# A change to a kernel

A Trainium2 kernel in raw Bass. Each change is traced through the code before it is run; then its result is given, and at the end why.

## The inputs

From the reference program:

~~~python
kernel_name = 'mk_audio_tower_d1_tok_audfeat4096_r4_b67b80'
~~~

The reference program's inputs, by name, type and shape:

~~~text
x: float32 [32, 256, 256]
L0_tok_W_proj: float32 [1024, 1024]
L0_tok_b_proj: float32 [1024]
L0_tok_ln_g: float32 [1024]
L0_tok_ln_b: float32 [1024]
L0_tok_W_wgen: float32 [1024, 40]
L0_tok_b_wgen: float32 [40]
L0_tok_W_ff: float32 [1024, 1024]
L0_tok_b_ff: float32 [1024]
L0_attn_w_qkv: float32 [1536, 1024]
L0_attn_b_qkv: float32 [1536]
L0_attn_w_o: float32 [1024, 512]
L0_attn_b_o: float32 [1024]
L0_ffn_up: float32 [16, 64, 256]
L0_ffn_down: float32 [16, 256, 64]
L0_ffn_perm: int32 [1024]
~~~

## The kernel

This version passes the check below. Parts that the changes do not touch are left out, as marked.

~~~python
import concourse.bass as bass
from concourse import mybir
from contextlib import ExitStack
BATCH, FRAMES, CHANNELS, STRIDE = 32, 256, 256, 4
SEQ = FRAMES // STRIDE
D = CHANNELS * STRIDE
TOKENS = BATCH * SEQ
P = 128
KB = D // P
N = 512
CH = TOKENS // N
TILES = N // P
TAPS, CONV_HEADS = 5, 8
LOGITS = TAPS * CONV_HEADS
PART = 512
HEAD = 64
PAIRS = PART // P
FF_HEADS, FF_IN, FF_MID = 16, 64, 256
FFB = 2 * FF_MID // P
# ... lines 20 to 25 left out
UNITS = TILES * CONV_HEADS
def audio_tower(nc, x_t, w_proj, w_ff, w_gen, w_qkv_t, w_o_t, up, down, vecs, b_gen, perm, *outs):
# ... lines 28 to 31 left out
    vals_s = nc.dram_tensor("vals_s", [CH, P, PAIRS * N], F32, kind="Internal").ap()
    h2_s = [nc.dram_tensor(f"h2_s{c}", [D, N], F32, kind="Internal").ap() for c in range(CH)]
    stat_s = nc.dram_tensor("stat_s", [2 * CH, 2, N], F32, kind="Internal").ap()
    band_s = nc.dram_tensor("band_s", [UNITS * BAND], F32, kind="Internal").ap()
    ctx = ExitStack()
    with ctx:
        base = (nc.sbuf_base + 63) // 64 * 64
        def place(name, shape, dt, at):
            return nc.alloc_sbuf_tensor_at(name, shape, dt, offset=base + at)
        def sem(name):
            return ctx.enter_context(nc.semaphore(name))
        KIB = 1024
        R1, R2, CONST = 0, 64 * KIB, 128 * KIB
        STAGE = CONST + 7 * KIB
        LNT = STAGE + 8 * KIB
        E = LNT + 10 * KIB
        ident = place("ident", [P, P], F32, CONST)
# ... lines 49 to 56 left out
        maskf = place("maskf", [P, P], F32, LNT)
# ... lines 58 to 66 left out
        wg_raw = place("wg_raw", [P, KB, LOGITS], F32, LNT + 6 * KIB)
        acc = place("acc", [P, N], F32, LNT)
        sq = place("sq", [P, 2, N], F32, LNT + 2 * KIB)
        vacc = place("vacc", [P, N], F32, LNT + 6 * KIB)
        rstd = place("rstd", [P, N], F32, LNT + 8 * KIB)
# ... lines 72 to 103 left out
        wk_h = place("wk_h", [P, KB, PART], F32R, R1 + 32 * KIB)
        wk_l = place("wk_l", [P, KB, PART], F32R, R1 + 48 * KIB)
        wv_h = place("wv_h", [P, KB, PART], F32R, R2)
        wv_l = place("wv_l", [P, KB, PART], F32R, R2 + 16 * KIB)
        wq_h = place("wq_h", [P, KB, PART], F32R, R2 + 32 * KIB)
        wq_l = place("wq_l", [P, KB, PART], F32R, R2 + 48 * KIB)
        xc_h = place("xc_h", [P, KB, N], F32R, E)
        xc_l = place("xc_l", [P, KB, N], F32R, E + 16 * KIB)
        qk_h = place("qk_h", [P, 2, N], F32R, E + 32 * KIB)
        qk_l = place("qk_l", [P, 2, N], F32R, E + 36 * KIB)
        pr = place("pr", [P, 2, N], F32, E + 40 * KIB)
        pt_h = place("pt_h", [P, 2, N], F32R, E + 44 * KIB)
        pt_l = place("pt_l", [P, 2, N], F32R, E + 48 * KIB)
        vo = place("vo", [P, N], F32, E + 52 * KIB)
        wo_h = place("wo_h", [P, PAIRS, D], F32R, R2)
        wo_l = place("wo_l", [P, PAIRS, D], F32R, R2 + 16 * KIB)
# ... lines 120 to 125 stand in the diff
        dn_h = place("dn_h", [P, KB * FFB, P], F32R, R1 + 32 * KIB)
        dn_l = place("dn_l", [P, KB * FFB, P], F32R, R1 + 48 * KIB)
        gt = place("gt", [P, FFB, N], F32, R2)
        g_h = place("g_h", [P, FFB, N], F32R, R2 + 8 * KIB)
        g_l = place("g_l", [P, FFB, N], F32R, R1)
        hg = place("hg", [P, 2 * KB, N], F32, R2 + 16 * KIB)
        dd = place("dd", [P, KB, N], F32, R2 + 48 * KIB)
        xd_h = place("xd_h", [P, KB, N], F32R, E)
        xd_l = place("xd_l", [P, KB, N], F32R, E + 16 * KIB)
        mtd = place("mtd", [P, N], F32, E + 48 * KIB)
        rtd = place("rtd", [P, N], F32, E + 50 * KIB)
        bank = [ctx.enter_context(nc.psum_tensor(f"bank{i}", [P, N], F32)) for i in range(8)]
        LN_BANK = 6
        const_ld = sem("const_ld")
        masks_ok = sem("masks_ok")
# ... lines 141 to 162 left out
        c_ld, xc_sc, xc_hi, xc_lo, xc_used = (sem(s) for s in ("c_ld", "xc_sc", "xc_hi", "xc_lo", "xc_used"))
        v_mm, v_hi, v_lo, qk_mm, qk_hi, qk_lo = (
            sem(s) for s in ("v_mm", "v_hi", "v_lo", "qk_mm", "qk_hi", "qk_lo"))
        s_mm, s_masked, s_max, s_sub, s_exp, s_sum, s_rec, s_norm = (
            sem(s) for s in ("s_mm", "s_masked", "s_max", "s_sub", "s_exp", "s_sum", "s_rec", "s_norm"))
        pt_mm, pt_hi, pt_lo, pv_mm, vo_ev, vo_st = (
            sem(s) for s in ("pt_mm", "pt_hi", "pt_lo", "pv_mm", "vo_ev", "vo_st"))
        vs_ld, vs_hi, vs_lo, vs_used, o_mm, o_ev = (
            sem(s) for s in ("vs_ld", "vs_hi", "vs_lo", "vs_used", "o_mm", "o_ev"))
# ... lines 172 to 177 left out
        def since(e, s, c, per, k):
            if isinstance(c, int):
                if c * per + k > 0:
                    e.wait_ge(s, c * per + k)
            else:
                e.wait_ge(s, c * per + k)
# ... lines 184 to 188 left out
        def released(e, c, k, blocks, used, done):
            if k < blocks - 1:
                since(e, used, c, blocks - 1, k + 1)
            else:
                since(e, done, c, 8, 8)
        def weight_units():
            units = []
            for half in range(2):
                for k in range(KB):
                    cols = slice(half * N, half * N + N)
                    units.append((w_proj[k * P:(k + 1) * P, cols], wp_h[:, k, cols], wp_l[:, k, cols], "v"))
            for half in range(2):
                for k in range(KB):
                    cols = slice(half * N, half * N + N)
                    units.append((w_ff[k * P:(k + 1) * P, cols], wf_h[:, k, cols], wf_l[:, k, cols], "g"))
# ... lines 204 to 209 left out
            for half in range(2):
                for k in range(PAIRS):
                    cols = slice(half * N, half * N + N)
                    units.append((w_o_t[k * P:(k + 1) * P, cols], wo_h[:, k, cols], wo_l[:, k, cols], "g"))
            for k in range(0, KB, 2):
                src = up[2 * k:2 * k + 4].rearrange("(a s) d m -> (s d) a m", s=2)
                units.append((src, up_h[:, k:k + 2, :], up_l[:, k:k + 2, :], "g"))
            for head in range(0, FF_HEADS, 4):
                src = down[head:head + 4].rearrange("h (b p) d -> p h b d", p=P)
                sl = slice(2 * head, 2 * head + 8)
                units.append((src, dn_h[:, sl, :], dn_l[:, sl, :], "g"))
            return units
        units = weight_units()
        U_PROJ, U_FF, U_V, U_QK, U_O, U_UP, U_DN, U_END = 0, 16, 32, 40, 56, 64, 68, 72
# ... lines 224 to 229 left out
        def unit_load(e, u):
            if u >= 4:
                who = 0 if units[u - 4][3] == "v" else 1
                e.wait_ge((w_lo_v, w_lo_g)[who], lo_before[who][u - 3])
            src = units[u][0]
            if u >= U_DN:
                for i in range(4):
                    e.dma_start(stage[:, u % 4, i * P:(i + 1) * P].rearrange("p (b d) -> p b d", b=2),
                                src[:, i]).then_inc(stage_ld[u % 4], 16)
            else:
                dst = stage[:, u % 4, :]
                if u >= U_UP:
                    for i in range(2):
                        for s in range(2):
                            e.dma_start(stage[64 * s:64 * s + 64, u % 4, i * FF_MID:(i + 1) * FF_MID],
                                        up[4 * (u - U_UP) + 2 * i + s]).then_inc(stage_ld[u % 4], 16)
                else:
                    e.dma_start(dst, src).then_inc(stage_ld[u % 4], 16)
# ... lines 248 to 262 left out
        def unit_hi(act, u):
            act.wait_ge(stage_ld[u % 4], slot_count(u))
            for i, (st, h, _) in enumerate(unit_views(u)):
                ins = act.activation(h, st, ACT.Copy)
            ins.then_inc(w_hi, 1)
        def unit_lo(e, u):
# ... lines 269 to 271 left out
            for i, (st, h, l) in enumerate(unit_views(u)):
                ins = e.tensor_tensor(l, st, h.bitcast(F32), ALU.subtract)
# ... lines 274 to 288 left out
        def ln_center_dve(v, L, k, src, dst):
            if k == 0:
                since(v, ln_mean, L, 1, 1)
            v.tensor_tensor(dst, src, bank[LN_BANK][:, :], ALU.subtract).then_inc(ln_d, 1)
# ... lines 293 to 321 left out
        def stat_copy_act(act, L, S):
# ... lines 323 to 325 left out
            act.activation(mean_t[:, :], bank[LN_BANK][:, :], ACT.Copy).then_inc(st_copied, 1)
        def stat_center_dve(v, L, S, k, src):
# ... lines 328 to 331 left out
            v.tensor_tensor(sq[:, k % 2, :], src, mean_t[:, :], ALU.subtract).then_inc(ln_d, 1)
# ... lines 333 to 338 left out
        def stat_var_pe(pe, L, S, b=LN_BANK):
# ... lines 340 to 350 left out
        def _(sp):
            for k in range(KB):
                unit_load(sp, U_PROJ + k)
# ... lines 354 to 358 left out
            for k in range(KB):
                unit_load(sp, U_PROJ + KB + k)
            sp.wait_ge(zero_ok, 1)
            sp.dma_start(band_s.rearrange("(p n) -> p n", p=P), zero[:, :]).then_inc(band_zeroed, 16)
            for u in range(U_FF, U_FF + 4):
                unit_load(sp, u)
# ... lines 365 to 401 left out
            def band_load(n):
# ... lines 403 to 407 left out
                src = band_s.rearrange("(u n) -> u n", u=UNITS)[:, TAPS - 1:TAPS - 1 + P * P]
                dst = band0 if n == 0 else band
                sp.dma_start(dst[:, :, :], src.rearrange("u (t n) -> t u n", t=P)).then_inc(band_ld, 16)
# ... lines 411 to 425 left out
            for u in range(U_FF + 4, U_V):
                unit_load(sp, u)
# ... lines 428 to 443 left out
            for c in range(CH):
# ... lines 445 to 447 left out
                    b_load(c + 2)
                if c == CH - 1:
                    for u in range(U_V, U_V + 4):
                        unit_load(sp, u)
                for m in range(KB):
                    if m == 2 and c + 1 < CH:
                        band_skew(c + 1)
                        band_load(c + 1)
                    ff_store(c, m)
                    if m == 5 and c == CH - 2:
                        sp.wait_ge(band_ld, 16 * CH)
                        c_load(0)
                    if m + 2 < KB:
                        res_load(c, m + 2)
            for u in range(U_V + 4, U_O):
# ... lines 463 to 473 stand in the diff
                elif c == 1:
                    sp.wait_ge(pv_mm, 8 * CH)
                else:
                    sp.wait_ge(ln_d, 8 * (2 * CH + c - 1))
                for g in range(2):
                    if c >= 2:
                        sp.wait_ge(o_st[c % 2][g], 16 * (c // 2))
                    sp.dma_start(h2[c % 2][:, 4 * g:4 * g + 4, :], h1_s[c, :, g * 4 * N:(g + 1) * 4 * N])\
                      .then_inc(o_ld[c % 2][g], 16)
            def vo_store(c, m):
                sp.wait_ge(vo_ev, 8 * c + 2 * m + 2)
                sp.dma_start(vals_s[c, :, m * N:(m + 1) * N], vo[:, :]).then_inc(vo_st, 16)
            c_load(1)
            for c in range(CH):
# ... lines 488 to 501 stand in the diff
            h2_load(1)
            def d_stat_load(n):
                sp.wait_ge(st_st, 32 * (CH + n + 1))
                if n > 0:
                    sp.wait_ge(xd_sc, 8 * n)
                sp.dma_start(mtd[:, :], stat_s[CH + n, 0].partition_broadcast(P)).then_inc(d_ld, 16)
                sp.dma_start(rtd[:, :], stat_s[CH + n, 1].partition_broadcast(P)).then_inc(d_ld, 16)
            for c in range(CH):
                if c + 1 < CH:
                    vs_load(c + 1)
                if c > 0:
                    stat_store(CH + c - 1, 0)
                for g in range(2):
                    sp.wait_ge(o_ev, 8 * c + 4 * g + 4)
                    sp.dma_start(h2_s[c][g * 4 * P:(g + 1) * 4 * P, :].rearrange("(k p) n -> p k n", p=P),
# ... lines 517 to 530 left out
        def _(g):
            for t, value in ((ident, 0.0), (mean_w, 1.0 / D), (eps, EPS), (valid, 1.0), (maskf, 1.0), (negs, OTHER)):
                g.memset(t[:, :], value).then_inc(masks_ok, 1)
            g.wait_ge(masks_ok, 6)
            g.affine_select(out=ident[:, :], in_=ident[:, :], compare_op=ALU.not_equal, fill=1.0, base=0,
# ... lines 536 to 549 left out
            def a_sum(c, ks):
                for k in ks:
# ... lines 552 to 582 left out
            for u in range(U_V, U_O):
                if units[u][3] == "g":
                    unit_lo(g, u)
            with g.Fori(1, CH) as n:
# ... lines 587 to 589 left out
                for k in range(KB):
                    g.tensor_tensor(dc[:, k, :], dc[:, k, :], rstd[:, :], ALU.mult).then_inc(xc_sc, 1)
            g.wait_ge(v_mm, 4 * CH)
            for u in range(U_O, U_UP):
# ... lines 594 to 604 left out
            def gather(n):
                for half in range(2):
                    g.wait_ge(o_st[n % 2][half], 16 * (n // 2 + 1))
                if n == 1:
                    g.wait_ge(o_mm, 8 * CH)
# ... lines 610 to 636 left out
        def _(act):
            act.dma_start(wg_raw[:, :, :], w_gen.rearrange("(k p) n -> p k n", p=P)).then_inc(wg_ok, 16)
            def a_high(c, k):
                since(act, a_ld[k], c, 16, 16)
                released(act, c - 1, k, KB, a_used, a_mm)
                act.activation(xa_h[:, k, :], xs[:, k, :], ACT.Copy).then_inc(a_hi, 1)
            for k in range(KB):
                unit_hi(act, U_PROJ + k)
                a_high(0, k)
            for k in range(KB):
                unit_hi(act, U_PROJ + KB + k)
            act.wait_ge(wg_ok, 16)
            act.activation(wg_h[:, :, :], wg_raw[:, :, :], ACT.Copy).then_inc(wg_ok, 1)
# ... lines 650 to 674 left out
            def y_base(n, k):
# ... lines 676 to 678 left out
                src, dst = (db0, yb0) if isinstance(n, int) and n == 0 else (db, yb)
                act.activation(dst[:, k, :], src[:, k, :], ACT.Identity,
                               bias=vec[:, LN_B + k:LN_B + k + 1]).then_inc(y_b, 1)
            def y_high(n, k):
                since(act, yr_used, n, 8, k - 1)
                src = db0 if isinstance(n, int) and n == 0 else db
                act.activation(yr_h[:, k % 2, :], src[:, k, :], ACT.Identity,
                               bias=vec[:, LN_B + k:LN_B + k + 1]).then_inc(yr_hi, 1)
            def gate_logits(n):
                since(act, yr_used, n, 8, 8)
                since(act, lgt_mm, n - 1, 1, 1)
                act.activation(lg[:, :], bank[7][0:LOGITS, :], ACT.Copy).then_inc(lg_ev, 1)
# ... lines 691 to 693 left out
            def turn_evac(n, h):
                since(act, yt_mm, n, 8, h + 1)
                since(act, cv_mm, n, 8, h - 1)
                act.activation(yt_h[:, h % 2, :], bank[YT_BANK + h % 2][:, :], ACT.Copy).then_inc(yt_hi, 1)
                since(act, at_mm, n, 8, h + 1)
                act.activation(ar_h[:, h % 2, :], bank[AT_BANK + h % 2][:, :], ACT.Copy).then_inc(ar_hi, 1)
            def conv_high(n, h):
                since(act, cv_mm, n, 8, h + 1)
                act.activation(cv_h[:, h, :], bank[CV_BANK + h % 2][:, :], ACT.Copy).then_inc(cv_hi, 1)
# ... lines 703 to 725 left out
            for u in range(U_FF, U_FF + 4):
                unit_hi(act, u)
# ... lines 728 to 737 left out
            for u in range(U_FF + 4, U_FF + 8):
                unit_hi(act, u)
# ... lines 740 to 743 left out
            def c_std(n):
                if isinstance(n, int) and n == 0:
                    last = lambda e: e.wait_ge(st_st, 32 * CH)
                else:
                    last = lambda e: since(e, xc_sc, n - 1, 8, 8)
                ln_std_act(act, n + CH, last)
            def xc_high(n, k):
                since(act, xc_sc, n, 8, k + 1)
                released(act, n - 1, k, KB, xc_used, qk_mm)
                act.activation(xc_h[:, k, :], dc[:, k, :], ACT.Copy).then_inc(xc_hi, 1)
            def b_step(c, ahead):
                first = isinstance(c, int) and c == 0
                for k in range(KB if ahead else 0):
                    y_base(c + 1, k)
                    y_high(c + 1, k)
                    if first:
                        unit_hi(act, U_FF + 8 + k)
# ... lines 761 to 780 left out
                    if h == CONV_HEADS:
                        ff_relu(c, 6)
                    if ahead and h > 0:
                        conv_high(c + 1, h - 1)
                ff_relu(c, 7)
            chunks(act, 0, CH - 1, lambda c: b_step(c, True))
            b_step(CH - 1, False)
            def c_softmax_exp(c, m):
                for j in range(2):
                    since(act, s_sub, c, 8, 2 * m + j + 1)
                    act.activation(pr[:, j, :], pr[:, j, :], ACT.Exp).then_inc(s_exp, 1)
            def c_qk(c, m):
                for i, b0 in ((0, B_Q), (1, B_K)):
                    since(act, qk_mm, c, 8, 2 * m + i + 1)
                    if i == 0:
# ... lines 796 to 806 stand in the diff
                    since(act, pv_mm, c, 8, 2 * m + j + 1)
                    if j == 0:
                        since(act, vo_st, c, 64, 16 * m)
                    act.activation(vo[rowsj, :], bank[7][rowsj, :], ACT.Identity,
                                   bias=vec[rowsj, B_V + m:B_V + m + 1]).then_inc(vo_ev, 1)
            for u in range(U_V, U_V + 16):
                unit_hi(act, u)
            def c_values(c, ts):
                for t in ts:
# ... lines 816 to 821 stand in the diff
            c_qk(0, 0)
            def c_step(c, ahead):
                later = not (isinstance(c, int) and c == 0)
                c_softmax_exp(c, 0)
                if later:
                    c_vals(c - 1, PAIRS - 1)
                    c_values(c, range(TILES))
                if ahead:
                    c_squares(c + 1)
                c_qk(c, 1)
                c_pt(c, 0)
                c_softmax_exp(c, 1)
# ... lines 834 to 845 stand in the diff
                    for k in range(KB):
                        xc_high(c + 1, k)
# ... lines 848 to 853 stand in the diff
                if ahead:
                    c_qk(c + 1, 0)
# ... lines 856 to 873 stand in the diff
            def xd_high(n, k):
                since(act, xd_sc, n, 8, k + 1)
                since(act, up_mm, n - 1, 32, 4 * k + 4)
                act.activation(xd_h[:, k, :], dd[:, k, :], ACT.Copy).then_inc(xd_hi, 1)
            for c in range(CH):
                if c > 0:
                    L = 2 * CH + c - 1
                    if c == 1:
                        act.wait_ge(vo_st, 64 * CH)
                    stat_copy_act(act, L, CH + c - 1)
                    for k in range(KB):
                        stat_square_act(act, L, k)
                if c + 1 < CH:
                    vs_high(c + 1, range(PAIRS - 1))
                if c > 0:
                    stat_std_act(act, L, VAR_BANK)
                if c + 1 < CH:
                    vs_high(c + 1, [PAIRS - 1])
# ... lines 892 to 895 left out
            def gelus(c, a):
                for i in range(FFB):
# ... lines 898 to 902 left out
                    act.activation(g_h[:, i, :], gt[:, i, :], ACT.Copy).then_inc(g_hi, 1)
# ... lines 904 to 921 left out
        def _(v):
            def a_low(c, k):
                since(v, a_hi, c, 8, k + 1)
                v.tensor_tensor(xa_l[:, k, :], xs[:, k, :], xa_h[:, k, :].bitcast(F32),
                                ALU.subtract).then_inc(a_lo, 1)
# ... lines 927 to 932 left out
            v.tensor_tensor(wg_l[:, :, :], wg_raw[:, :, :], wg_h[:, :, :].bitcast(F32), ALU.subtract).then_inc(wg_ok, 1)
# ... lines 934 to 943 left out
            def y_center(n, k):
# ... lines 945 to 947 left out
                v.tensor_tensor(t[:, k, :], t[:, k, :], mt[:, :], ALU.subtract).then_inc(y_cent, 1)
# ... lines 949 to 953 left out
            def y_prep(n, ks=range(KB)):
                for k in ks:
                    y_center(n, k)
                for k in ks:
                    y_scale(n, k)
            def y_low(n, k):
                since(v, y_b, n, 8, k + 1)
                since(v, yr_hi, n, 8, k + 1)
                src = yb0 if isinstance(n, int) and n == 0 else yb
                v.tensor_tensor(yr_l[:, k % 2, :], src[:, k, :], yr_h[:, k % 2, :].bitcast(F32),
                                ALU.subtract).then_inc(yr_lo, 1)
            def gates(n):
# ... lines 966 to 975 left out
                v.tensor_tensor(lg5[:, :, :], lg5[:, :, :], mx5[:, :].unsqueeze(2).to_broadcast(per),
                                ALU.subtract).then_inc(sm5, 1)
# ... lines 978 to 986 left out
            def turn_low(n, h):
                since(v, yt_hi, n, 8, h + 1)
                v.tensor_tensor(yt_l[:, h % 2, :], bank[YT_BANK + h % 2][:, :],
                                yt_h[:, h % 2, :].bitcast(F32), ALU.subtract).then_inc(yt_lo, 1)
                since(v, ar_hi, n, 8, h + 1)
                v.tensor_tensor(ar_l[:, h % 2, :], bank[AT_BANK + h % 2][:, :],
                                ar_h[:, h % 2, :].bitcast(F32), ALU.subtract).then_inc(ar_lo, 1)
            def conv_low(n, h):
                since(v, cv_hi, n, 8, h + 1)
                v.tensor_tensor(cv_l[:, h, :], bank[CV_BANK + h % 2][:, :],
                                cv_h[:, h, :].bitcast(F32), ALU.subtract).then_inc(cv_lo, 1)
# ... lines 998 to 1034 left out
            def c_scale_first():
                ln_rstd_dve(v, CH)
                v.wait_ge(ln_sq, 8 * CH + 8)
                for k in range(KB):
                    v.tensor_tensor(dc[:, k, :], dc[:, k, :], rstd[:, :], ALU.mult).then_inc(xc_sc, 1)
            def xc_low(n, k):
                since(v, xc_hi, n, 8, k + 1)
                since(v, xc_sc, n, 8, k + 1)
                v.tensor_tensor(xc_l[:, k, :], dc[:, k, :], xc_h[:, k, :].bitcast(F32),
                                ALU.subtract).then_inc(xc_lo, 1)
            def c_qk(c, m):
                for i, b0 in ((0, B_Q), (1, B_K)):
                    since(v, qk_hi, c, 8, 2 * m + i + 1)
                    v.scalar_tensor_tensor(out=qk_l[:, i, :], in0=bank[i][:, :],
                                           scalar=vec[:, b0 + m:b0 + m + 1], in1=qk_h[:, i, :].bitcast(F32),
                                           op0=ALU.add, op1=ALU.subtract).then_inc(qk_lo, 1)
            def c_softmax_in(c, m):
                for j in range(2):
# ... lines 1053 to 1058 left out
                                      negs[:, :].unsqueeze(1).to_broadcast([P, TILES, P])).then_inc(s_masked, 1)
                    since(v, s_masked, c, 8, i)
                    v.tensor_reduce(smax[:, j, :], view, AX.X, ALU.max).then_inc(s_max, 1)
                    since(v, s_max, c, 8, i)
                    since(v, pt_mm, c, 8, i - 2)
                    v.tensor_tensor(pr[:, j, :].rearrange("p (t n) -> p t n", t=TILES), view,
                                    smax[:, j, :].unsqueeze(2).to_broadcast([P, TILES, P]),
                                    ALU.subtract).then_inc(s_sub, 1)
            def c_softmax_out(c, m):
                for j in range(2):
                    i = 2 * m + j + 1
                    view = pr[:, j, :].rearrange("p (t n) -> p t n", t=TILES)
                    since(v, s_exp, c, 8, i)
                    v.tensor_reduce(ssum[:, j, :], view, AX.X, ALU.add).then_inc(s_sum, 1)
                    since(v, s_sum, c, 8, i)
                    v.reciprocal(ssum[:, j, :], ssum[:, j, :]).then_inc(s_rec, 1)
# ... lines 1075 to 1084 stand in the diff
            for k in range(KB):
                xc_low(0, k)
            for u in range(U_V, U_V + 16):
                if units[u][3] == "v":
                    unit_lo(v, u)
            def c_values(c, ts):
                for t in ts:
                    since(v, v_hi, c, 4, t + 1)
                    v.tensor_tensor(v_l[:, t, :], bank[t][:, :], v_h[:, t, :].bitcast(F32),
                                    ALU.subtract).then_inc(v_lo, 1)
            c_values(0, range(TILES))
            for u in range(U_V + 16, U_O):
# ... lines 1097 to 1102 stand in the diff
                c_softmax_out(c, 0)
                if later:
                    c_values(c, range(TILES))
                if ahead:
                    c_center(c + 1)
                c_qk(c, 1)
                c_pt(c, 0)
                c_softmax_in(c, 1)
                c_softmax_out(c, 1)
# ... lines 1112 to 1117 stand in the diff
                c_softmax_out(c, 2)
                if ahead:
                    for k in range(KB):
                        xc_low(c + 1, k)
                c_qk(c, 3)
                c_pt(c, 2)
                c_softmax_in(c, 3)
# ... lines 1125 to 1138 stand in the diff
                    v.wait_ge(o_mm, 8 * c + m + 1)
                    v.scalar_tensor_tensor(out=h2[c % 2][:, m, :], in0=bank[m][:, :],
                                           scalar=vec[:, B_O + m:B_O + m + 1], in1=h2[c % 2][:, m, :],
                                           op0=ALU.add, op1=ALU.add).then_inc(o_ev, 1)
            def o_center(c, ks):
                for k in ks:
                    stat_center_dve(v, 2 * CH + c, CH + c, k, h2[c % 2][:, k, :])
            def d_prep(n, ks):
                for k in ks:
                    if k == 0:
                        since(v, g_ld, n, 16 * KB, 16 * KB)
                        since(v, d_ld, n, 32, 32)
                    since(v, xd_lo, n - 1, 8, k + 1)
                    since(v, xd_hi, n - 1, 8, k + 1)
                    if isinstance(n, int):
                        dst, src, mean = dd[:, k, :], hg[:, hg_block(n) + k, :], mtd[:, :]
                    else:
                        dst, src, mean = dd[:, k:k + 1, :], hg[:, bass.ds(hg_block(n) + k, 1), :], mtd[:, :].unsqueeze(1)
                    v.tensor_tensor(dst, src, mean, ALU.subtract).then_inc(d_cent, 1)
                for k in ks:
                    since(v, d_cent, n, 8, k + 1)
                    v.tensor_tensor(dd[:, k, :], dd[:, k, :], rtd[:, :], ALU.mult).then_inc(xd_sc, 1)
            def xd_low(n, k):
                since(v, xd_sc, n, 8, k + 1)
# ... lines 1163 to 1169 stand in the diff
                o_evac(c, A_GROUPS[0])
                if c > 0:
                    o_center(c - 1, range(4, KB))
                o_evac(c, A_GROUPS[1])
                if c + 1 < CH:
                    o_low(c + 1, range(PAIRS - 1))
                else:
                    d_prep(0, range(4, KB))
                o_evac(c, A_GROUPS[2])
                if c + 1 < CH:
                    o_low(c + 1, [PAIRS - 1])
                if c > 0:
                    stat_recip_dve(v, 2 * CH + c - 1)
                if c == CH - 2:
                    d_prep(0, range(4))
            xd_low(0, 0)
            xd_low(0, 1)
            def d_add(c, a):
                since(v, g_used, c, 32, 4 * a + 4)
                if isinstance(c, int):
                    dst, src = hg[:, hg_block(c) + a, :], bank[4 + a % 2][:, :]
                else:
                    dst, src = hg[:, bass.ds(hg_block(c) + a, 1), :], bank[4 + a % 2][:, :].unsqueeze(1)
                v.tensor_tensor(dst, src, dst, ALU.add).then_inc(d_ev, 1)
            def d_step(c, ahead):
                first = isinstance(c, int) and c == 0
                for a in range(KB):
                    for i in range(FFB):
                        since(v, g_hi, c, 32, 4 * a + i + 1)
                        v.tensor_tensor(g_l[:, i, :], gt[:, i, :], g_h[:, i, :].bitcast(F32),
                                        ALU.subtract).then_inc(g_lo, 1)
# ... lines 1201 to 1218 left out
        def _(pe):
            def a_group(c, g, k):
# ... lines 1221 to 1229 left out
                for m in ms:
                    cols = slice(m * P, (m + 1) * P)
                    mm = split3(pe, bank[m][:, :], (wp_h[:, k, cols], wp_l[:, k, cols]),
                                (xa_h[:, k, :], xa_l[:, k, :]), k == 0, k == KB - 1)
                    if k == KB - 1:
                        mm.then_inc(a_mm, 1)
                if g == 2 and k < KB - 1:
                    mm.then_inc(a_used, 1)
# ... lines 1238 to 1253 left out
            def gate_block(n, k):
# ... lines 1255 to 1260 left out
                mm = split3(pe, bank[7][0:LOGITS, :], (wg_h[:, k, :], wg_l[:, k, :]),
                            (yr_h[:, k % 2, :], yr_l[:, k % 2, :]), k == 0, k == KB - 1)
                mm.then_inc(yr_used, 1)
            def gate_turn(n):
                for t in range(TILES):
                    mm = pe.transpose(bank[gate_turn_bank(n)][:, t * LOGITS:(t + 1) * LOGITS],
                                      lg[:, t * P:(t + 1) * P], ident[0:LOGITS, 0:LOGITS])
                mm.then_inc(lgt_mm, 1)
            def turn(n, h):
# ... lines 1270 to 1279 left out
                for t in range(TILES):
                    mm = pe.transpose(bank[YT_BANK + h % 2][:, t * P:(t + 1) * P], y[:, h, t * P:(t + 1) * P],
                                      ident[:, :])
                mm.then_inc(yt_mm, 1)
# ... lines 1284 to 1287 left out
                for t in range(TILES):
                    mm = pe.transpose(bank[AT_BANK + h % 2][:, t * P:(t + 1) * P], b[:, t * CONV_HEADS + h, :],
                                      ident[:, :])
                mm.then_inc(at_mm, 1)
            def conv(n, h):
# ... lines 1293 to 1298 left out
                for t in range(TILES):
                    cols = slice(t * P, (t + 1) * P)
                    mm = split3(pe, bank[CV_BANK + h % 2][:, cols], (yt_h[:, h % 2, cols], yt_l[:, h % 2, cols]),
                                (ar_h[:, h % 2, cols], ar_l[:, h % 2, cols]), True, True)
                mm.then_inc(cv_mm, 1)
            def ff_group(c, g, k):
# ... lines 1305 to 1309 left out
                for m in ms:
                    cols = slice(m * P, (m + 1) * P)
                    mm = split3(pe, bank[m][:, :], (wf_h[:, k, cols], wf_l[:, k, cols]),
                                (cv_h[:, k, :], cv_l[:, k, :]), k == 0, k == KB - 1)
                    if k == KB - 1:
                        mm.then_inc(ff_mm, 1)
# ... lines 1316 to 1375 left out
            def c_values(c, ts):
                if isinstance(c, int) and c == 0:
                    pe.wait_ge(ff_ev, 8 * CH)
                elif 2 in ts:
                    since(pe, pt_lo, c - 1, 8, 8)
                else:
                    since(pe, qk_lo, c, 8, 2)
                for k in range(KB):
# ... lines 1384 to 1386 left out
                    for t in ts:
                        cols = slice(t * P, (t + 1) * P)
                        mm = split3(pe, bank[t][:, :], (xc_h[:, k, cols], xc_l[:, k, cols]),
                                    (wv_h[:, k, :], wv_l[:, k, :]), k == 0, k == KB - 1)
                        if k == KB - 1:
                            mm.then_inc(v_mm, 1)
            def c_qk(c, m, beside=None):
# ... lines 1394 to 1398 left out
                cols = slice(m * P, (m + 1) * P)
                for k in range(KB):
# ... lines 1401 to 1404 left out
                    for i, (wh, wl) in enumerate(((wq_h, wq_l), (wk_h, wk_l))):
                        mm = split3(pe, bank[i][:, :], (wh[:, k, cols], wl[:, k, cols]),
                                    (xc_h[:, k, :], xc_l[:, k, :]), k == 0, k == KB - 1)
                        if k == KB - 1:
                            mm.then_inc(qk_mm, 1)
                    if m == PAIRS - 1 and k < KB - 1:
                        mm.then_inc(xc_used, 1)
                    if beside and k == 3:
                        beside()
            def c_scores(c, m):
                since(pe, qk_lo, c, 8, 2 * m + 2)
                for j in range(2):
                    since(pe, s_sub, c, 8, 2 * m + j - 1)
                    r = slice(HEAD * j, HEAD * j + HEAD)
                    for t in range(TILES):
                        cols = slice(t * P, (t + 1) * P)
# ... lines 1421 to 1427 stand in the diff
                        since(pe, v_lo, c, 4, 4)
# ... lines 1429 to 1435 stand in the diff
                    since(pe, pt_lo, c, 8, 2 * m + j + 1)
                    since(pe, vo_ev, c, 8, 2 * m + j)
                    since(pe, v_lo, c, 4, 4)
                    for t in range(TILES):
                        cols = slice(t * P, (t + 1) * P)
                        pair = slice(m * P, (m + 1) * P)
                        mm = split3(pe, bank[7][:, cols], (v_h[:, t, pair], v_l[:, t, pair]),
                                    (pt_h[:, j, cols], pt_l[:, j, cols]), True, True)
                    mm.then_inc(pv_mm, 1)
            def c_step(c, ahead):
                later = not (isinstance(c, int) and c == 0)
                c_scores(c, 0)
                if later:
                    c_values(c, (0, 1))
                    c_mix(c - 1, 3)
                    c_values(c, (2, 3))
                if ahead:
                    ln_mean_pe(pe, c + 1 + CH)
                c_qk(c, 1)
                c_turn(c, 0)
                c_scores(c, 1)
                c_qk(c, 2, (lambda: ln_var_pe(pe, c + 1 + CH)) if ahead else None)
                c_mix(c, 0)
                c_turn(c, 1)
                c_scores(c, 2)
                c_qk(c, 3)
                c_mix(c, 1)
                c_turn(c, 2)
# ... lines 1464 to 1476 stand in the diff
                    wait_units(pe, U_O + PAIRS * g + k + 1)
                if k == 0 and c > 0:
                    pe.wait_ge(o_ev, 8 * (c - 1) + ms[-1] + 1)
                if k == 0 and g == 1 and c > 1:
                    pe.wait_ge(ln_std, 2 * CH + c - 1)
                if k == 0 and g == 2 and c > 0:
                    pe.wait_ge(st_copied, CH + c)
                if g == 0:
                    since(pe, vs_lo, c, 4, k + 1)
                for m in ms:
                    cols = slice(m * P, (m + 1) * P)
                    mm = split3(pe, bank[m][:, :], (wo_h[:, k, cols], wo_l[:, k, cols]),
                                (vs_h[:, k, :], vs_l[:, k, :]), k == 0, k == PAIRS - 1)
                    if k == PAIRS - 1:
# ... lines 1491 to 1499 stand in the diff
                            pe.wait_ge(o_ev, 8 * c)
                            stat_mean_pe(pe, 2 * CH + c - 1)
                        if c > 0 and (g, k) == (2, 3):
                            pe.wait_ge(o_ev, 8 * c + VAR_BANK + 1)
                            stat_var_pe(pe, 2 * CH + c - 1, CH + c - 1, VAR_BANK)
            def ff_up(c, a, i):
                j, blk = i // 2, i % 2
                if i == 0:
                    since(pe, xd_lo, c, 8, a + 1)
                since(pe, gelu_ok, c, 32, 4 * a + i - 3)
                r = slice(FF_IN * j, FF_IN * (j + 1))
                cols = slice(blk * P, (blk + 1) * P)
                mm = split3(pe, bank[i][:, :], (up_h[r, a, cols], up_l[r, a, cols]),
                            (xd_h[r, a, :], xd_l[r, a, :]), True, True)
                mm.then_inc(up_mm, 1)
            def ff_down(c, a, i):
# ... lines 1516 to 1518 left out
                mm = split3(pe, bank[4 + a % 2][:, :], (dn_h[:, FFB * a + i, :], dn_l[:, FFB * a + i, :]),
                            (g_h[:, i, :], g_l[:, i, :]), i == 0, i == FFB - 1)
                mm.then_inc(g_used, 1)
# ... lines 1522 to 1525 left out
                            ff_up(c, a + 1, i)
                        elif ahead:
                            ff_up(c + 1, 0, i)
                        ff_down(c, a, i)
                    if isinstance(c, int) and c == 0 and a == 0:
                        stat_mean_pe(pe, 3 * CH - 1)
                if isinstance(c, int) and c == 0:
                    stat_var_pe(pe, 3 * CH - 1, 2 * CH - 1)
            pe.wait_ge(o_ev, 8 * CH)
            pe.wait_ge(ln_std, 3 * CH - 1)
            wait_units(pe, U_END)
            for i in range(FFB):
                ff_up(0, 0, i)
            chunks(pe, 0, CH - 1, lambda c: d_step(c, True))
            d_step(CH - 1, False)
A_GROUPS = [(0, 1, 2), (3, 4, 5), (6, 7)]
# ... lines 1542 to 1548 stand in the diff
XD_SPLIT = {4: (0, 1), 5: (2, 3), 6: (4, 5), 7: (6, 7)}
def hg_block(n):
    return (n + 1) % 2 * KB
def gate_turn_bank(n):
    return 0 if isinstance(n, int) and n == 0 else 7
def kernel(**inputs):
    import numpy as np
    import concourse.bacc as bacc
    from concourse.bass_utils import run_bass_kernel_spmd
    a = {k: np.asarray(v) for k, v in inputs.items()}
    def cols(v):
        return v.reshape(-1, P).T
    arrays = {
        "x_t": a["x"].reshape(TOKENS, D).T,
        "w_proj": a["L0_tok_W_proj"],
        "w_ff": a["L0_tok_W_ff"],
# ... lines 1565 to 1569 left out
        "vecs": np.concatenate([cols(a["L0_tok_b_proj"]), cols(a["L0_tok_ln_g"]), cols(a["L0_tok_ln_b"]),
                                cols(a["L0_tok_b_ff"]), cols(a["L0_attn_b_o"]), cols(a["L0_attn_b_qkv"])], axis=1),
        "b_gen": a["L0_tok_b_wgen"],
        "perm": cols(a["L0_ffn_perm"]),
# ... lines 1574 to 1586 left out
~~~

## The check

Each version is built for the chip and then run in the instruction-level simulator with its race detector on. The run must end, and the outputs must be finite and agree with the reference within bounds. A version can fail by a data race, a semaphore race, a deadlock, NaN or inf, wrong values, a read of memory that it has not written, or a refusal by the build. The simulator fills memory that was never written with NaN and refuses most reads of bytes that still belong to an earlier tile. The race detector takes semaphore waits and drains, with what follows from them, as order. Queue order serves between TensorE's matmuls and transposes, except in the row-tile case below; on another engine it does not order a compute instruction's write after an earlier compute instruction's read, whatever the distance. It also counts as data races, when nothing orders them, two engines on one PSUM bank and 32-partition quadrant, reads included; two matmuls from different row tiles of one tiling mode into one bank and quadrant; and two Pool instructions in which different Q7 cores both read or both write the same 16 partitions, the cores being counted from each operand's start partition. A wait on an engine's compute instruction covers its earlier compute instructions. Most reads of SBUF or PSUM bytes last written under another tensor's name are refused, padding included.

## Change 1, to the kernel above

~~~diff
--- before.py
+++ after.py
@@ -120,6 +120,7 @@
         vs_h = place("vs_h", [P, PAIRS, N], F32R, R1)
         vs_l = place("vs_l", [P, PAIRS, N], F32R, R1 + 8 * KIB)
         vs = place("vs", [P, PAIRS, N], F32, E + 16 * KIB)
+        vs0 = place("vs0", [P, PAIRS, N], F32, LNT)
         h2 = [place(f"h2_{i}", [P, KB, N], F32, E + 32 * i * KIB) for i in range(2)]
         up_h = place("up_h", [P, KB, FF_MID], F32R, R1 + 16 * KIB)
         up_l = place("up_l", [P, KB, FF_MID], F32R, R1 + 24 * KIB)
@@ -463,11 +464,11 @@
                 unit_load(sp, u)
             def vs_load(c):
                 if c == 0:
-                    sp.wait_ge(qk_mm, 8 * CH)
+                    sp.wait_ge(xc_sc, 8 * CH)
                 else:
                     sp.wait_ge(vs_lo, 4 * c)
                 sp.wait_ge(vo_st, 16 * 4 * (c + 1))
-                sp.dma_start(vs[:, :, :], vals_s[c]).then_inc(vs_ld, 16)
+                sp.dma_start((vs0 if c == 0 else vs)[:, :, :], vals_s[c]).then_inc(vs_ld, 16)
             def h2_load(c):
                 if c == 0:
                     sp.wait_ge(qk_mm, 8 * CH)
@@ -488,14 +489,15 @@
                 if c + 1 == CH:
                     for u in range(U_O, U_O + 4):
                         unit_load(sp, u)
+                    vs_load(0)
                 for m in range(PAIRS):
                     if m == PAIRS - 1 and c + 2 < CH:
                         c_load(c + 2)
                     vo_store(c, m)
-                    if c + 1 == CH:
-                        unit_load(sp, U_O + 4 + m)
+                    if c + 1 == CH and m < 2:
+                        unit_load(sp, U_O + 4 + 2 * m)
+                        unit_load(sp, U_O + 5 + 2 * m)
                         if m == 1:
-                            vs_load(0)
                             h2_load(0)
             for u in range(U_UP, U_END):
                 unit_load(sp, u)
@@ -796,11 +798,11 @@
                         since(act, s_mm, c, 8, 2 * m)
                     act.activation(qk_h[:, i, :], bank[i][:, :], ACT.Identity,
                                    bias=vec[:, b0 + m:b0 + m + 1]).then_inc(qk_hi, 1)
-            def c_pt(c, m):
+            def c_pt(c, m, banks=PT_BANK):
                 for j in range(2):
                     since(act, pt_mm, c, 8, 2 * m + j + 1)
                     since(act, pv_mm, c, 8, 2 * m + j - 1)
-                    act.activation(pt_h[:, j, :], bank[PT_BANK[j]][:, :], ACT.Copy).then_inc(pt_hi, 1)
+                    act.activation(pt_h[:, j, :], bank[banks[j]][:, :], ACT.Copy).then_inc(pt_hi, 1)
             def c_vals(c, m):
                 for j in range(2):
                     rowsj = slice(HEAD * j, HEAD * j + HEAD)
@@ -816,6 +818,12 @@
                     since(act, v_mm, c, 4, t + 1)
                     since(act, pv_mm, c - 1, 8, 8)
                     act.activation(v_h[:, t, :], bank[t][:, :], ACT.Copy).then_inc(v_hi, 1)
+            def vs_high(c, ks):
+                for k in ks:
+                    since(act, vs_ld, c, 16, 16)
+                    released(act, c - 1, k, PAIRS, vs_used, o_mm)
+                    src = vs0 if c == 0 else vs
+                    act.activation(vs_h[:, k, :], src[:, k, :], ACT.Copy).then_inc(vs_hi, 1)
             c_values(0, range(TILES))
             for u in range(U_V + 16, U_O):
                 unit_hi(act, u)
@@ -834,12 +842,11 @@
                 if not ahead:
                     for u in range(U_O, U_O + 4):
                         unit_hi(act, u)
+                    vs_high(0, range(PAIRS))
                 if ahead:
                     c_std(c + 1)
                 c_qk(c, 2)
                 c_vals(c, 0)
-                if not ahead:
-                    unit_hi(act, U_O + 4)
                 c_pt(c, 1)
                 c_softmax_exp(c, 2)
                 if ahead:
@@ -848,6 +855,7 @@
                 c_qk(c, 3)
                 c_vals(c, 1)
                 if not ahead:
+                    unit_hi(act, U_O + 4)
                     unit_hi(act, U_O + 5)
                 c_pt(c, 2)
                 c_softmax_exp(c, 3)
@@ -856,18 +864,12 @@
                 c_vals(c, 2)
                 if not ahead:
                     unit_hi(act, U_O + 6)
-                c_pt(c, 3)
+                    unit_hi(act, U_O + 7)
+                c_pt(c, 3, PT_BANK if ahead else PT_LAST)
                 if not ahead:
                     c_vals(c, 3)
-                    unit_hi(act, U_O + 7)
-            def vs_high(c, ks):
-                for k in ks:
-                    since(act, vs_ld, c, 16, 16)
-                    released(act, c - 1, k, PAIRS, vs_used, o_mm)
-                    act.activation(vs_h[:, k, :], vs[:, k, :], ACT.Copy).then_inc(vs_hi, 1)
             chunks(act, 0, CH - 1, lambda c: c_step(c, True))
             c_step(CH - 1, False)
-            vs_high(0, range(PAIRS))
             act.wait_ge(dn_zero, 2)
             for u in range(U_UP, U_END):
                 unit_hi(act, u)
@@ -1075,10 +1077,10 @@
                     since(v, s_rec, c, 8, i)
                     v.tensor_tensor(view, view, ssum[:, j, :].unsqueeze(2).to_broadcast([P, TILES, P]),
                                     ALU.mult).then_inc(s_norm, 1)
-            def c_pt(c, m):
+            def c_pt(c, m, banks=PT_BANK):
                 for j in range(2):
                     since(v, pt_hi, c, 8, 2 * m + j + 1)
-                    v.tensor_tensor(pt_l[:, j, :], bank[PT_BANK[j]][:, :], pt_h[:, j, :].bitcast(F32),
+                    v.tensor_tensor(pt_l[:, j, :], bank[banks[j]][:, :], pt_h[:, j, :].bitcast(F32),
                                     ALU.subtract).then_inc(pt_lo, 1)
             c_center(0)
             c_scale_first()
@@ -1097,6 +1099,12 @@
                 if units[u][3] == "v":
                     unit_lo(v, u)
             c_qk(0, 0)
+            def o_low(c, ks):
+                for k in ks:
+                    since(v, vs_hi, c, 4, k + 1)
+                    src = vs0 if c == 0 else vs
+                    v.tensor_tensor(vs_l[:, k, :], src[:, k, :], vs_h[:, k, :].bitcast(F32),
+                                    ALU.subtract).then_inc(vs_lo, 1)
             def c_step(c, ahead):
                 later = not (isinstance(c, int) and c == 0)
                 c_softmax_in(c, 0)
@@ -1112,6 +1120,8 @@
                 if ahead:
                     since(v, ln_std, c + 1 + CH, 1, 1)
                     v.reciprocal(rstd[:, :], rstd[:, :]).then_inc(ln_rstd, 1)
+                else:
+                    o_low(0, range(PAIRS))
                 c_qk(c, 2)
                 c_pt(c, 1)
                 c_softmax_in(c, 2)
@@ -1125,14 +1135,9 @@
                 c_softmax_out(c, 3)
                 if ahead:
                     c_qk(c + 1, 0)
-                c_pt(c, 3)
+                c_pt(c, 3, PT_BANK if ahead else PT_LAST)
             chunks(v, 0, CH - 1, lambda c: c_step(c, True))
             c_step(CH - 1, False)
-            def o_low(c, ks):
-                for k in ks:
-                    since(v, vs_hi, c, 4, k + 1)
-                    v.tensor_tensor(vs_l[:, k, :], vs[:, k, :], vs_h[:, k, :].bitcast(F32),
-                                    ALU.subtract).then_inc(vs_lo, 1)
             def o_evac(c, ms):
                 for m in ms:
                     v.wait_ge(o_ld[c % 2][m // 4], 16 * (c // 2 + 1))
@@ -1163,7 +1168,6 @@
                 since(v, xd_hi, n, 8, k + 1)
                 v.tensor_tensor(xd_l[:, k, :], dd[:, k, :], xd_h[:, k, :].bitcast(F32),
                                 ALU.subtract).then_inc(xd_lo, 1)
-            o_low(0, range(PAIRS))
             for c in range(CH):
                 if c > 0:
                     o_center(c - 1, range(4))
@@ -1421,7 +1425,7 @@
                         mm = split3(pe, bank[4 + j][:, cols], (qk_h[r, 0, cols], qk_l[r, 0, cols]),
                                     (qk_h[r, 1, cols], qk_l[r, 1, cols]), True, True)
                     mm.then_inc(s_mm, 1)
-            def c_turn(c, m):
+            def c_turn(c, m, banks=PT_BANK):
                 for j in range(2):
                     since(pe, s_norm, c, 8, 2 * m + j + 1)
                     if m == 0 and j == 0:
@@ -1429,7 +1433,7 @@
                     since(pe, pt_lo, c, 8, 2 * m + j - 1)
                     for t in range(TILES):
                         cols = slice(t * P, (t + 1) * P)
-                        mm = pe.transpose(bank[PT_BANK[j]][:, cols], pr[:, j, cols], ident[:, :])
+                        mm = pe.transpose(bank[banks[j]][:, cols], pr[:, j, cols], ident[:, :])
                     mm.then_inc(pt_mm, 1)
             def c_mix(c, m):
                 for j in range(2):
@@ -1464,13 +1468,12 @@
                 c_scores(c, 3)
                 if ahead:
                     c_qk(c + 1, 0)
-                c_mix(c, 2)
-                c_turn(c, 3)
+                    c_mix(c, 2)
+                    c_turn(c, 3)
             c_values(0, range(TILES))
             c_qk(0, 0)
             chunks(pe, 0, CH - 1, lambda c: c_step(c, True))
             c_step(CH - 1, False)
-            c_mix(CH - 1, 3)
             def o_group(c, g, k):
                 ms = A_GROUPS[g]
                 if c == 0 and g < 2:
@@ -1491,9 +1494,18 @@
                         mm.then_inc(o_mm, 1)
                 if g == 2 and k < PAIRS - 1:
                     mm.then_inc(vs_used, 1)
+            c_mix(CH - 1, 2)
+            for k in range(PAIRS):
+                o_group(0, 0, k)
+            pe.wait_ge(vo_ev, 8 * CH - 2)
+            c_turn(CH - 1, 3, PT_LAST)
+            pe.wait_ge(s_sub, 8 * CH)
+            for k in range(PAIRS):
+                o_group(0, 1, k)
+            c_mix(CH - 1, 3)
             pe.wait_ge(vo_ev, 8 * CH)
             for c in range(CH):
-                for g in range(3):
+                for g in range(2 if c == 0 else 0, 3):
                     for k in range(PAIRS):
                         o_group(c, g, k)
                         if c > 0 and (g, k) == (0, 2):
@@ -1542,7 +1554,7 @@
 YT_BANK, AT_BANK, CV_BANK = 0, 2, 4
 GATES_AT = [{0: (0,), 1: (1, 2), 2: (3, 4), 3: (5, 6), 4: (7,)}, {4: (0, 1), 5: (2, 3), 6: (4, 5), 7: (6, 7)}]
 TURN_AFTER = [6, 8]
-PT_BANK = [2, 3]
+PT_BANK, PT_LAST = (2, 3), (6, 7)
 VAR_BANK = 3
 XD_PREP = {3: (0, 1), 4: (2, 3), 5: (4, 5), 6: (6, 7)}
 XD_FIRST = {0: (2, 3), 1: (4, 5), 2: (6, 7)}
~~~

### Trace

1. The hunks in order. CH = 32·64/512 = 4.
- `vs0`, 8 KiB at `LNT`, over `acc`, `sq`, `vacc`.
- `vs_load(0)` waits `xc_sc` 32 instead of `qk_mm` 32, and writes `vs0`.
- SP chunk 3: `vs_load(0)` follows units 56..59; units 60, 61 load at m=0 and 62, 63 at m=1.
- ACT `c_pt` takes `banks`; `vs_high` is defined earlier and its call for chunk 0 moves into `c_step(3)`; `unit_hi` of units 60..63 is regrouped.
- DVE `c_pt` takes `banks`; `o_low(0)` moves after `c_softmax_out(3, 1)`.
- PE `c_turn` takes `banks`. For the last chunk, `c_mix(3,2)`, `o_group(0,0)`, `c_turn(3,3,PT_LAST)`, `o_group(0,1)`, `c_mix(3,3)` run in that order, and the chunk-0 loop keeps only g=2.
- `PT_LAST = (6, 7)`.

2. Is `vs0` free when loaded? Its size is 4·512·4 = 8192 bytes per partition, LNT to LNT+8 KiB. `rstd` at LNT+8 KiB stays clear. `xc_sc` reaches 32 only after Pool's eighth multiply for n=3, which uses the final `rstd` of that LayerNorm and so follows the variance taken from `sq`/`vacc`. Some of that chain's lines are left out, but no further LayerNorm runs in the last C step. The DMA also waits `vo_st` 64. ACT writes `vo` only after `since(act, vo_st, c, 64, 16 * m)`, so one store is in flight at a time and 64 does mean chunk 0's four stores. `vals_s[0]` has landed.

3. Who writes LNT next? In the lines shown, `o_center(0, ...)` puts `sq` there on DVE at c=1. DVE has by then waited `o_mm` in `o_evac(0, ...)`, PE's `o_group(0,0,k)` waited `vs_lo`, and `o_low` waited `vs_hi`. Both readers of `vs0` are ordered before that write.

4. Can `vs_load(1)` now hit `xc_l` at E+16 KiB, since `vs_lo` 4 comes early? SP passes `h2_load(0)`, with `sp.wait_ge(qk_mm, 8 * CH)`, before it. That wait covers the last PE reads of `xc_l`, so the removed wait is replaced.

5. `vs_h`/`vs_l` at R1..R1+16 KiB are now written during `c_step(3)`. The placements of `dc`, `v_h`, `v_l` are left out. If `dc` is there, its reads precede `xc_lo` 32 and the `v_mm` wait of ACT. Nothing is concluded about the other case.

6. Does the new SP/ACT order deadlock? SP enters c=3 after `vo_store(2,3)`, which needs `c_vals(2,3)`, early in ACT's `c_step(3)`. SP then loads 56..59 and `vs0`. ACT does `unit_hi` 56..59 and `vs_high(0)`, whose `released` counts are 3·(-1)+k+1 ≤ 0 for k=0..2 and 8·(-1)+8 = 0 for k=3, so no wait. DVE's `o_low(0)` then gets `vs_hi` 1..4. ACT continues to `c_vals(3,0)`, giving `vo_ev` 26; SP stores and loads 60, 61 after their slots' lows. ACT reaches `unit_hi` 60 only after `c_vals(3,1)`, whose `vo_st` wait is met by that store. Units 62, 63 load after `vo_ev` 28, while ACT needs them after `c_vals(3,2)`. No cycle appears.

7. PE banks for group 0: banks 0, 1 were last read as Q/K; `c_scores(3,3)` waited `qk_lo` 32. Bank 2 was last read by `c_pt(3,2)`, j=0, `pt_lo` 29; `c_mix(3,2)` waited 29 and 30. Group 1 uses 3, 4, 5: bank 3 is freed by `pt_lo` 30, and banks 4, 5 by `pe.wait_ge(s_sub, 8 * CH)`. These are closed.

8. `c_turn(3,3,PT_LAST)`: j=0 writes bank 6 and j=1 writes bank 7. Bank 7 is also the PV output. `pe.wait_ge(vo_ev, 8 * CH - 2)` is 30, so `c_vals(3,2)` has read bank 7 before the transpose. The entry to the bank is ordered.

9. Is the exit ordered too? The transposed j=1 block stays in bank 7 until ACT `c_pt(3,3)` j=1 (`pt_hi` 32) and DVE j=1 (`pt_lo` 32) have read it. PE's `c_mix(3,3)` at j=0 writes `bank[7][:, cols]`, all 128 partitions, the pair slice having 128 columns. Its waits are `pt_lo` 24+6+0+1 = 31, `vo_ev` 24+6 = 30 and `v_lo` 16. `pt_lo` 31 is DVE's read of bank 6. DVE's read of bank 7 comes after that instruction, and ACT's read raises `pt_hi` 32, which `pt_lo` 31 does not need.

10. Does anything between the turn and the mix cover it? `s_sub` 32 precedes the softmax output. `o_group(0,1,k)` waits `wait_units(pe, U_O + PAIRS * g + k + 1)`, at most unit 63. ACT's `unit_hi(63)` stands before its `c_pt(3, 3)`, so Pool's low half of unit 63 says nothing about `pt_hi` 32. The `vs_lo` wait is under g == 0 and at most 4. The c > 0 waits do not apply. PE order orders only PE. In earlier steps banks 2, 3 held the transposes, so a mix after the first half alone was harmless; with bank 7 in both roles it is not.

11. The twelve `split3` products of `o_group(0,1)` give the readers time, so values may come out right. That is elapsed time, not a semaphore. The Trainium skill's PSUM page asks for guarding by bank and quadrant, and says a TensorE write meeting a reader there is a collision. Here even the bytes are the same.

12. Remaining places: `o_group(0,2)` uses banks 6, 7 after `pe.wait_ge(vo_ev, 8 * CH)`; c_mix j=1 waited `pt_lo` 32, so bank 6 is free. `vs_high(1)` waits `vs_used` 1..3 and `o_mm` 8, still produced in the last group. Both hold.

13. Weighing: no deadlock and no build refusal is visible; step 5 is open only for lack of lines. The unordered pair on bank 7, `c_mix(3,3)` j=0 against ACT's and DVE's reads of transpose j=1, exists on every schedule for a detector that counts only waits and drains, with what follows from them. The forecast is a data race.

Verdict before the run: it fails with a data race (chance of passing: 4 in 100).

### Result

The version failed with a data race.

~~~text
PsumBankConflict: PSUM bank conflict (core 0): PE WRITE(bank7) and the earlier Activation READ(bank7) both use PSUM bank 7, partitions 0-31, and nothing orders them: the earlier instruction is Activation instruction #584 and engine PE is only synchronized with Activation instructions through #583.
Prior Instruction I-3061 : ACT Activation wait:S[pv_mm]>=30 out=[dt.float32r@pt_h_116_set+512:[[1024, 128], [1, 512]]] in=[dt.float32@bank7_set:[[512, 128], [1, 512]], 0, 1, 0] func=ActivationFunctionType.Copy  update:S[pt_hi]++1
Current Instruction I-10380 :  PE Matmult wait:S[v_lo]>=16 out=[dt.float32@bank7_set:[[512, 128], [1, 128]]] in=[dt.float32r@pt_h_116_set:[[1024, 128], [1, 128]], dt.float32r@v_h_103_set+384:[[2048, 128], [1, 128]]] start_tensor_calc=True stop_tensor_calc=False tile_size=(128, 128) tile_position=(0, 0) 
~~~

## Trying a fix

Step 9 found this. PE's matmul at `v_lo` 16 is `c_mix(3, 3)`, j=0, writing `bank7`; the Activation read waiting `pv_mm` 30 and raising `pt_hi` is ACT's `c_pt(3, 3)`, j=1. PE knows ACT through #583, the j=0 copy behind `pt_lo` 31, but not #584. `pt_lo` 32 covers both readers.

~~~diff
--- before.py
+++ after.py
@@ -1503,4 +1503,5 @@
             for k in range(PAIRS):
                 o_group(0, 1, k)
+            pe.wait_ge(pt_lo, 8 * CH)
             c_mix(CH - 1, 3)
             pe.wait_ge(vo_ev, 8 * CH)
~~~

`pt_lo` 32 is raised by DVE after its read of bank 7, and that instruction waited `pt_hi` 32, so both reads precede the mix. No cycle follows: the last copy needs only `pt_mm` 32 and `pv_mm` 30, both raised earlier on PE. The count is exact, since 4 chunks give 8 each. The remaining risk is a hidden second race around the early writes of `vs_h` and `vs_l`, whose former tenants are left out. Chance of passing: 88 in 100.

The patched version passed the check.

The run confirms that the added wait closes the bank 7 race and brings no deadlock; the patched version was not run on a chip. The patch cures the fault and keeps the whole change. It gives up one overlap: the j=0 products of `c_mix(3,3)` no longer start while the j=1 transpose is being read. The doubt about `vs_h` and `vs_l` rested on left-out placements, and the check reported nothing there.

## Why change 1 failed

The deciding rule is that of the check and of the Trainium skill's PSUM page: two engines on one bank and quadrant need a semaphore between them. Before the change, `PT_BANK` = `[2, 3]` kept every transpose of `c_turn` out of bank 7, so a wait for the first half was enough.

The page says that a collision raises an error and that readers mostly get wrong data; here the transposed bytes could also be overwritten. The matmuls of `o_group(0, 1, k)` only give time, so the collision could also occur on a chip (not run).

The trace in hindsight. The forecast before the first run was right. Step 9 decided it with the j=0 wait, and step 10 ruled out cover from `s_sub` and the unit waits. The message names the ACT half of the pair; DVE's read is the other half.

Step 5 rested on left-out placements and step 2 partly on left-out LayerNorm lines. The patched version differs from the failing one by the wait alone and passed, so for the checker the doubts about `vs0`, R1 and a deadlock close.

To carry over. When a change moves an intermediate into a PSUM bank that another product also uses, check that the next writer is ordered, by its own wait or by one it follows, after the last reader on another engine of the same bank and quadrants: a per-half count sized for separate banks can be one short.
